# A change to a kernel

A Trainium2 kernel in raw Bass. Each change is traced through the code before it is run; then its result is given, and at the end why.

## The inputs

The reference program's inputs, by name, type and shape:

~~~text
x: float32 [32, 128, 128]
ctx_1024: float32 [32, 120, 128]
fside_BxSxS2_0: float32 [32, 128, 120]
mask_BxSxS2_ik1: int32 [32, 128, 120]
mask_1x1xSxS2_bk1: bool [1, 1, 128, 120]
g_xattn: float32 [2]
g_ffn: float32 [2]
L0_xattn_wq_k: float32 [128, 128]
L0_xattn_wq_b: float32 [128]
L0_xattn_wk_k: float32 [128, 128]
L0_xattn_wk_b: float32 [128]
L0_xattn_wv_k: float32 [128, 128]
L0_xattn_wv_b: float32 [128]
L0_xattn_wo_k: float32 [128, 128]
L0_xattn_wo_b: float32 [128]
L0_ffn_Wg: float32 [128, 8]
L0_ffn_W1: float32 [8, 128, 512]
L0_ffn_b1: float32 [8, 512]
L0_ffn_W2: float32 [8, 512, 128]
L0_ffn_b2: float32 [8, 128]
L1_xattn_w_q: float32 [128, 128]
L1_xattn_b_q: float32 [128]
L1_xattn_w_k: float32 [128, 128]
L1_xattn_b_k: float32 [128]
L1_xattn_w_v: float32 [128, 128]
L1_xattn_b_v: float32 [128]
L1_xattn_w_o: float32 [128, 128]
L1_xattn_b_o: float32 [128]
L1_ffn_Wg: float32 [8, 128]
L1_ffn_W1: float32 [8, 512, 128]
L1_ffn_b1: float32 [8, 512]
L1_ffn_Wo: float32 [128, 256]
L1_ffn_bo: float32 [128]
~~~

## The kernel

This version passes the check below. Parts that the changes do not touch are left out, as marked.

~~~python
from contextlib import ExitStack
import concourse.bass as bass
from concourse import mybir
B, S, S2, D = 32, 128, 120, 128
H = 16
DH = D // H
E = 8
HID0 = 512
HID1 = 256
TOPK = 2
TOKENS = B * S
CAP = -(-TOKENS * TOPK * 105 // (E * 100))
SLOTS = E * CAP
CB = 4
NCH = B // CB
CT = CB * S
CK = CB * S2
RING = 3
RING_Y = 8
PAIRS = H // 2
HALF = 64
SLOT_ROWS = 6 * DH
SPARE = HALF - SLOT_ROWS
EPS_LN = 1e-5
EPS_GATE = 1e-9
SCALE = 1.0 / float(DH) ** 0.5
NEG_ADD = -998244352.0
NEG_SET = -float(2 ** 100)
SKIP = float(2 ** 20)
ALU = mybir.AluOpType
ACT = mybir.ActivationFunctionType
# ... lines 32 to 37 left out
AX_X = mybir.AxisListType.X
RING_O = 8
RING_E = 4
NC0 = HID0 // 128
GW = 3 * 128
GROUPS = [(a, min(GW, CAP - a)) for a in range(0, CAP, GW)]
NG = len(GROUPS)
JOBS = [(e, a, w) for e in range(E) for a, w in GROUPS]
NJ = len(JOBS)
LAG_TURN, LAG_INV, LAG_ROWS, LAG_SUM, LAG_O = 3, 6, 8, 9, 11
ROUTE_STEPS = 26
WEIGH_STEPS = 17
PAIRS_E = E // 2
R_UP, R_SG, R_GA, R_ACC = 3, 3, 4, 3
UNITS = B * PAIRS_E
class Waits:
    def __init__(self, eng):
        self.eng, self.stood = eng, {}
    def wait_ge(self, sem, value):
        if value > self.stood.get(sem.name, 0):
            self.stood[sem.name] = value
            self.eng.wait_ge(sem, value)
def start_slot(P):
    return {1: 0, 2: 5}.get(P, 16 * (P - 2))
NEAR = dict(k_project=0, k_take=1, k_part0=1, k_left0=1, k_part1=2, k_left1=2, k_out=(1, 2, 3), k_fetch=12,
            stat=0, power=1, norm=3, turn=4, turned=5, bias=8,
            q_project=5, q_take=6, q_part0=6, q_left0=6, q_part1=7, q_left1=7, q_out=(6, 7, 8), q_fetch=12)
FAR = dict(k_project=0, k_take=1, k_part0=2, k_left0=3, k_part1=3, k_left1=4, k_out=(5, 7, 9), k_fetch=16,
           stat=0, power=1, norm=4, turn=12, turned=13, bias=14,
           q_project=16, q_take=17, q_part0=18, q_left0=19, q_part1=19, q_left1=20, q_out=(21, 23, 25), q_fetch=28)
def prep_at(P):
    return NEAR if P == 1 else FAR
POST = dict(stat=0, power=1, norm=4, turn=12, turned=13, gate=16, logits=17, top=18, one_hot=19, exp=20,
            ranks=23, take_ranks=24, positions=25, slots=27, send=28, weigh=24, add_bo=29)
def out_slot(c):
    return 4 * (CB * c + CB - 1) + LAG_O
OUT = dict(project=2, add=4)
def after_slot(j):
    return out_slot(j) + OUT["add"] + 1
SLOTS_MAIN = out_slot(NCH - 1) + 1
SLOTS_ALL = after_slot(NCH - 1) + POST["send"] + CB * TOPK + 1
def step_count(n, k):
    return n * ROUTE_STEPS + k if n < NCH else NCH * ROUTE_STEPS + (n - NCH) * WEIGH_STEPS + k
def flamingo(nc, t, out, scratch):
    top = ExitStack()
    def sem(name):
        return top.enter_context(nc.semaphore(name))
    def sems(name, n):
        return [sem(f"{name}{k}_") for k in range(n)]
    def sb(stack, name, shape, dt=F32):
        return stack.enter_context(nc.sbuf_tensor(name, shape, dt))
    x = sb(top, "x_rows", [S, B, D])
    ctxT = sb(top, "ctx_T", [D, B * S2])
    wq = sb(top, "wq", [D, 2, D])
    wk = sb(top, "wk", [D, 2, D])
    wv = sb(top, "wv", [D, 2, D])
    wo = sb(top, "wo", [D, 2, D])
    cols = sb(top, "bias_cols", [D, 4])
    bv = sb(top, "bv_rows", [S, 2, D])
    bo = sb(top, "bo_rows", [S, 2, D])
    tg_x = sb(top, "tanh_g_xattn", [S, 2])
# ... lines 99 to 110 left out
    rs = sb(top, "ln_rstd", [S, 2, 6, CB])
    slot_w = sb(top, "slot_weight", [S, TOPK, B])
    slot_put = sb(top, "slot_put", [S, TOPK, B], I32)
    slot_get = sb(top, "slot_get", [S, TOPK, B], I32)
    ps = top.enter_context(nc.psum_tensor("psum", [128, 8, 512], F32))
    v_rows = sb(top, "v_rows", [S2, 2, CB, D])
# ... lines 117 to 126 left out
    ix8 = sb(top, "r_index", [S, CB, E], U32)
    ixf = sb(top, "r_index_f", [S, TOPK, CB])
    oh = sb(top, "r_onehot", [S, TOPK, CB, E])
    oh_b = sb(top, "r_onehot_sum", [S, CB, E], BF16)
    run_b = sb(top, "r_running", [S, E], BF16)
    run_f = sb(top, "r_running_f", [S, E])
    tot_f = sb(top, "r_chunk_total", [S, E])
    prod = sb(top, "r_prod", [S, TOPK, CB, E])
    pos = sb(top, "r_pos", [S, TOPK, CB])
    keep = sb(top, "r_keep", [S, TOPK, CB])
    dest = sb(top, "r_dest", [S, TOPK, CB])
    tmp = sb(top, "r_tmp", [S, TOPK, CB])
    gate_e = sb(top, "r_gate", [S, 3, CB])
    class Attention:
        def __init__(self, stack, l):
            def buf(name, shape, dt=F32):
                return sb(stack, f"{name}{l}", shape, dt)
            self.neg = buf("neg_rows", [S, 2, CB, S2] if l == 0 else [S, 1, 1, S2], BF16)
            self.shift = buf("shift", [S, 2, H])
# ... lines 146 to 148 left out
            self.rden = buf("inverse_rows", [128, 2, S])
            self.expS = buf("exp", [S, RING_E, 4, S2])
            self.expT = buf("exp_T", [S2, 2, H, S])
            self.oT = buf("o_T", [128, RING_O, S])
# ... lines 153 to 171 left out
    feed = ExitStack()
    got = sb(feed, "got_rows", [128, RING_Y, TOPK, D])
    xTs = sb(feed, "xn_T_out", [D, CT])
    xT1 = sb(feed, "xn_T1", [D, 2, CT])
# ... lines 176 to 188 left out
    def laid(flat, dt, lo, n, width):
        return flat.bitcast(dt)[:, lo:lo + n * width].rearrange("p (s n) -> p s n", s=n)
    sg, ga, acc = (laid(q_flat, F32, lo * CT, n, CT) for lo, n in ((0, R_SG), (R_SG, R_GA), (R_SG + R_GA, R_ACC)))
    total, gT = (laid(k_flat, F32, lo * CT, 2, HID1) for lo in (2 * E + 4, 2 * E + 5))
    atts = (att0, att1)
    q_dram, k_dram = (scratch[n] for n in ("q", "k"))
    S_BANKS, T_BANKS, BANK_AV = (0, 1, 2), (3, 4), 5
    H_BANKS, TURN_BANKS, Y_BANKS = (0, 1, 2, 3), (4, 5), (6, 7)
    A_BANKS, B_BANKS = (0, 1, 2), (3, 4, 5)
# ... lines 198 to 207 left out
    mask_in, neg_done, group_in = sem("mask"), sem("neg"), sems("group", 2)
    score, row_max, exp_done, turned, taken_v, taken_a = sem("score"), sem("row_max"), sem("exp"), sem("exp_turned"), sem("exp_T_v"), sem("exp_T_a")
    inverse, inv_spread, inv_T, inv_rows, v_spread, av, o_T, mm_o, x_new = sem("inverse"), sem("spread_inv"), sem("inv_T"), sem("inv_rows"), sem("spread_v"), sem("av"), sem("o_T"), sem("out_project"), sem("x_new")
    mm_gate, mm_rank, rt, r_exp, zeroed, scatter = sem("gate_mm"), sem("rank_mm"), sem("r_step"), sem("r_exp"), sem("zero_slots"), sems("scatter", 2)
# ... lines 212 to 218 left out
    def wait_rows(on, c):
        if c == 0:
            on.wait_ge(ld_first, 96)
        else:
            on.wait_ge(ld_rows[min(c, 2) - 1], 32)
    def wait_x(on, l, c):
        if l == 0:
            wait_rows(on, c)
        else:
            on.wait_ge(combine, 2 * CB * (c + 1))
    def wait_y_out(on, upto):
        for k in range(NG):
            n = len([j for j in range(upto) if j % NG == k])
            on.wait_ge(y_out[k], 16 * n * (2 if k == NG - 1 else 1))
    def group_rows(n):
        full_, part_ = divmod(JOBS[n][2], 128)
        return full_, part_
    def wait_taken(on, G):
        if G < 0:
            return
        l, (u, r) = G // (4 * B), divmod(G % (4 * B), 4)
        if l == 0:
# ... lines 241 to 245 left out
    def ln_slot(who, n):
        return 0 if who == 0 else 1 + n % 2
    def split_of(k, C):
        width = CK if k else CT
        return full[:, k, 0:width], parts[:, k, :, 0:width], (k_out if k else q_out), (k_part if k else q_part), (k_left if k else q_left)
    def of_unit(w):
        i, p = divmod(w, PAIRS_E)
        c, b = divmod(i, CB)
        return i, c, b, p
    def row_behind(w, lag, at):
        i, p = divmod(w, PAIRS_E)
        return i - lag if p == at and 0 <= i - lag < B else None
    def tensor_program(pe):
        on = Waits(pe)
        turn_of = {"n": 0}
        emptied = [None, None]
        def misc(key, sem_, value):
# ... lines 263 to 267 left out
            bank_of[key] = 6 + k
            return ps[:, 6 + k, :]
        def turn_rows(who, n):
            bank = misc(("T", who, n), ln_Tout[who], n + 1)
            on.wait_ge(ld_first, 96)
            on.wait_ge(ln_norm[who], CB * (n + 1))
            for b in range(CB):
                ins = pe.transpose(bank[:, b * S:(b + 1) * S], xn[:, ln_slot(who, n), b, :], ident[:, :])
            ins.then_inc(ln_T[who], 1)
        def project_q(C):
            bank = misc(("q", C), q_proj, C + 1)
            on.wait_ge(ln_Tout[0], C + 1)
            pe.matmul(bank[:, 0:CT], wq[:, C // NCH, :], xnT[:, 0, :], start=True, stop=True).then_inc(mm_q, 1)
        def project_k(C):
            l, c = divmod(C, NCH)
            bank = misc(("k", C), k_proj, C + 1)
            wait_rows(on, c)
            on.wait_ge(ld_first, 96)
            pe.matmul(bank[:, 0:CK], wk[:, l, :], ctxT[:, c * CK:(c + 1) * CK], start=True, stop=True).then_inc(mm_k, 1)
# ... lines 287 to 309 left out
        def turn_exps(l, i, r):
            G = 4 * (l * B + i) + r
            on.wait_ge(exp_done, G + 1)
            wait_taken(on, G - 2)
            for u in range(4):
                ins = pe.transpose(ps[0:S2, T_BANKS[G % 2], u * S:(u + 1) * S], atts[l].expS[:, G % RING_E, u, :], ident[:, :])
            ins.then_inc(turned, 1)
        def weighted_sums(l, i):
            U, k2 = l * B + i, i % 2
# ... lines 319 to 328 left out
        def turn_inverse(l, i):
            U = l * B + i
            bank = misc(("i", U), inv_rows, U + 1)
            on.wait_ge(inv_spread, U + 1)
            pe.matmul(bank[:, 0:S], atts[l].invs[:, i % 2].rearrange("p h d -> p (h d)"), ident[:, :], start=True, stop=True).then_inc(inv_T, 1)
        def out_project(l, c):
            C = l * NCH + c
            bank = misc(("o", C), x_new, C + 1)
            on.wait_ge(o_T, CB * (C + 1))
            for b in range(CB):
                ins = pe.matmul(bank[:, b * D:(b + 1) * D], atts[l].oT[:, (CB * c + b) % RING_O, :], wo[:, l, :], start=True, stop=True)
            ins.then_inc(mm_o, 1)
        def gate_logits(n):
            bank = misc(("gate", n), rt, step_count(n, 1))
            on.wait_ge(ln_Tout[1], n + 1)
            for b in range(CB):
                ins = pe.matmul(bank[:, b * E:(b + 1) * E], xnT[:, 1, b * S:(b + 1) * S], wg[:, n // NCH, :], start=True, stop=True)
            ins.then_inc(mm_gate, 1)
        def ranks(n):
            bank = misc(("rank", n), rt, step_count(n, 10))
            on.wait_ge(run0, 2)
            on.wait_ge(rt, step_count(n, 8))
            for b in range(CB):
                srcs = [(tri_b, oh_b[:, b, :])] + [(ones_b, oh_b[:, j, :]) for j in range(b)] + [(ones_b, run_b[:, :])]
                for s_, (lhs, rhs) in enumerate(srcs):
                    ins = pe.matmul(bank[:, b * E:(b + 1) * E], lhs, rhs, start=(s_ == 0), stop=(s_ == len(srcs) - 1))
            ins.then_inc(mm_rank, 1)
        def behind(l, s):
            for P in range(1, NCH + 2):
                o, at = s - start_slot(P), prep_at(P)
                if o == at["k_project"] and (l == 0 or 1 < P < NCH):
                    project_k(l * NCH + P)
                if o == at["turn"] and P < NCH:
                    turn_rows(0, l * NCH + P)
                if o == at["q_project"] and P < NCH:
                    project_q(l * NCH + P)
            for j in range(NCH):
                o, n = s - after_slot(j), l * NCH + j
                if s - out_slot(j) == OUT["project"]:
                    out_project(l, j)
                if o == POST["turn"]:
                    turn_rows(1, n)
                if o == POST["gate"]:
                    gate_logits(n)
                if o == POST["ranks"] and l == 0:
                    ranks(n)
        def attention(l):
            if l == 0:
                project_k(0)
            turn_rows(0, l * NCH)
            project_q(l * NCH)
            if l == 0:
                project_v(0)
            for s in range(SLOTS_MAIN):
                i, r = divmod(s, 4)
                if i < B:
                    scores(l, i, r)
                if 0 <= s - LAG_TURN < 4 * B:
                    turn_exps(l, *divmod(s - LAG_TURN, 4))
                if (s - LAG_ROWS) % 4 == 0 and 0 <= s - LAG_ROWS < 4 * B:
                    turn_inverse(l, (s - LAG_ROWS) // 4)
                if (s - LAG_SUM) % 4 == 0 and 0 <= s - LAG_SUM < 4 * B:
                    weighted_sums(l, (s - LAG_SUM) // 4)
                if s % 16 == 12 and s // 16 + 1 < NCH:
                    project_v(l * NCH + s // 16 + 1)
                behind(l, s)
# ... lines 395 to 455 left out
        def turn1(i):
            bank = misc(("turn", i), f_gT, i + 1)
            on.wait_ge(f_total, i + 1)
            for hc in range(2):
                ins = pe.transpose(bank[:, hc * S:(hc + 1) * S], total[:, i % 2, hc * 128:(hc + 1) * 128], ident[:, :])
            ins.then_inc(f_turn, 1)
        def down1(i):
            bank = misc(("down", i), f_x, i + 1)
            on.wait_ge(f_gT, i + 1)
            on.wait_ge(ld_f1, 32)
            for hc in range(2):
                ins = pe.matmul(bank[:, 0:D], gT[:, i % 2, hc * S:(hc + 1) * S], vo[:, hc, :], start=(hc == 0), stop=(hc == 1))
            ins.then_inc(f_out, 1)
# ... lines 469 to 476 left out
        attention(0)
        for s in range(SLOTS_MAIN, SLOTS_ALL):
            behind(0, s)
        experts0()
        attention(1)
        for s in range(SLOTS_MAIN, SLOTS_ALL):
            behind(1, s)
            expert1(s - SLOTS_MAIN)
        for w in range(SLOTS_ALL - SLOTS_MAIN, UNITS + 2 * PAIRS_E):
            expert1(w)
    def scalar_program(act):
        on = Waits(act)
        def take_turned(who, n):
            on.wait_ge(ln_T[who], n + 1)
            if who == 0:
                on.wait_ge(mm_q, n)
            else:
                on.wait_ge(mm_gate, n)
            if who and n >= NCH:
                on.wait_ge(not_last_done, 1)
                on.wait_ge(xT_out, 16 * (n - NCH))
                act.activation(xTs[:, :], ps[:, bank_of[("T", who, n)], :], ACT.Identity, bias=ident[:, D - 1:D], scale=not_last[:, 0:1]).then_inc(f_xT, 1)
            act.copy(xnT[:, who, :], ps[:, bank_of[("T", who, n)], :]).then_inc(ln_Tout[who], 1)
        def take_projected(k, C):
            l = C // NCH
            f, p, dram_out, part, left = split_of(k, C)
            on.wait_ge(mm_k if k else mm_q, C + 1)
            on.wait_ge(cols_done, 2)
            on.wait_ge(left, 2 * C)
            act.activation(f, ps[:, bank_of[("k" if k else "q", C)], 0:CK if k else CT], ACT.Identity, bias=cols[:, 2 * l + k:2 * l + k + 1],
                           scale=1.0 if k else SCALE).then_inc(k_proj if k else q_proj, 1)
        def part0(k, C):
            f, p, dram_out, part, left = split_of(k, C)
            on.wait_ge(k_proj if k else q_proj, C + 1)
            on.wait_ge(dram_out, 48 * C)
            act.copy(p[:, 0, :], f).then_inc(part, 1)
        def make_gates():
            on.wait_ge(ld_w, 128)
            act.activation(tg_x[:, :], g_in[:, 0:2], ACT.Tanh).then_inc(tanh_done, 1)
            act.activation(tg_f[:, :], g_in[:, 2:4], ACT.Tanh).then_inc(tanh_done, 1)
        def exps(l, i, r):
            U = l * B + i
            G = 4 * U + r
            on.wait_ge(row_max, G + 1)
            on.wait_ge(turned, G - RING_E + 1)
            on.wait_ge(inverse, U - 1)
            for u in range(4):
# ... lines 524 to 527 left out
        def take_exps(l, i, r):
            U = l * B + i
            on.wait_ge(turned, 4 * U + r + 1)
            on.wait_ge(av, U - 1)
            act.copy(atts[l].expT[:, i % 2, 4 * r:4 * r + 4, :], ps[0:S2, T_BANKS[(4 * U + r) % 2], :].rearrange("p (h q) -> p h q", h=4)).then_inc(taken_a, 1)
        def take_inverse(l, i):
            U = l * B + i
            on.wait_ge(inv_T, U + 1)
            on.wait_ge(o_T, U - 1)
            act.copy(atts[l].rden[:, i % 2, :], ps[:, bank_of[("i", U)], 0:S]).then_inc(inv_rows, 1)
        def early(l, s):
            if (s - LAG_ROWS) % 4 == 1 and 0 < s - LAG_ROWS < 4 * B:
                take_inverse(l, (s - LAG_ROWS) // 4)
            for P in range(1, NCH + 2):
                o, C, at = s - start_slot(P), l * NCH + P, prep_at(P)
                if (l == 0 or 1 < P < NCH) and o == at["k_take"]:
                    take_projected(1, C)
                if P < NCH and o == at["turned"]:
                    take_turned(0, C)
                if P < NCH and o == at["q_take"]:
                    take_projected(0, C)
            for j in range(NCH):
                if s - after_slot(j) == POST["turned"]:
                    take_turned(1, l * NCH + j)
        def behind(l, s):
            for P in range(1, NCH + 2):
                o, C, at = s - start_slot(P), l * NCH + P, prep_at(P)
                if (l == 0 or 1 < P < NCH) and o == at["k_part0"]:
                    part0(1, C)
                if P < NCH and o == at["q_part0"]:
                    part0(0, C)
            for j in range(NCH):
                o, n = s - after_slot(j), l * NCH + j
                if l == 0 and o == POST["exp"]:
                    on.wait_ge(rt, step_count(n, 7))
                    act.activation(gate_e[:, 1, :], gate_e[:, 0, :], ACT.Exp).then_inc(r_exp, 1)
                if l == 1 and o == POST["exp"]:
                    on.wait_ge(rt, step_count(n, 8))
                    act.activation(cw[:, 1], cw[:, 0], ACT.Exp).then_inc(c_exp, 1)
                    act.activation(csum[:, 1, :], csum[:, 0, :], ACT.Exp).then_inc(c_exp, 1)
        def attention(l):
            if l == 0:
                take_projected(1, 0)
                part0(1, 0)
            take_turned(0, l * NCH)
            if l == 0:
                make_gates()
            take_projected(0, l * NCH)
            part0(0, l * NCH)
            for s in range(SLOTS_MAIN):
                i, r = divmod(s, 4)
                early(l, s)
                if l == 1 and r == (LAG_TURN + 3) % 4 and 0 <= s - LAG_TURN < 4 * B:
                    take_exps(l, *divmod(s - LAG_TURN, 4))
                if i < B:
                    exps(l, i, r)
                behind(l, s)
        def e_high(n):
            w = JOBS[n][2]
            on.wait_ge(e_T, n + 1)
            on.wait_ge(e_up, NC0 * (n - 1))
            act.copy(xeh[:, n % 2, 0:w], ps[:, TURN_BANKS[n % 2], 0:w]).then_inc(e_T_high, 1)
        def e_gelus(n):
            e_, a, w = JOBS[n]
            on.wait_ge(ld_w2, 32)
            on.wait_ge(e_down, n - 1)
            for q in range(NC0):
                on.wait_ge(e_up, NC0 * n + q + 1)
                act.activation(hT[:, n % 2, q, 0:w], ps[:, H_BANKS[q], 0:w], ACT.Gelu_apprx_tanh, bias=b1[:, e_, q:q + 1]).then_inc(e_gelu, 1)
        def experts0():
            e_high(0)
            for n in range(NJ):
                if n + 1 < NJ:
                    e_high(n + 1)
                e_gelus(n)
        def high_weights(e_):
            on.wait_ge(score, 8 * B)
            on.wait_ge(f_less, e_ + 1)
            on.wait_ge(ld_b1, 16 * E)
            act.copy(vh[:, e_, :], vw[:, e_, :]).then_inc(f_wh, 1)
        def high_rows(c):
            on.wait_ge(xT_in[c % 2], 16 * (c // 2 + 1))
            on.wait_ge(f_up, 2 * PAIRS_E * CB * (c - 1))
            act.copy(xh[:, c % 2, :], xT1[:, c % 2, :]).then_inc(f_xh, 1)
        def expert1(w):
# ... lines 613 to 628 left out
            if i_turn is not None:
                on.wait_ge(f_turn, i_turn + 1)
                on.wait_ge(f_out, i_turn - 1)
                act.copy(gT[:, i_turn % 2, :], ps[:, bank_of[("turn", i_turn)], 0:2 * S]).then_inc(f_gT, 1)
        attention(0)
        for s in range(SLOTS_MAIN, SLOTS_ALL):
            early(0, s)
            behind(0, s)
        experts0()
        attention(1)
        for s in range(SLOTS_MAIN, SLOTS_ALL):
            early(1, s)
            behind(1, s)
            expert1(s - SLOTS_MAIN)
        for w in range(SLOTS_ALL - SLOTS_MAIN, UNITS + 2 * PAIRS_E):
            expert1(w)
    def vector_program(dve):
        on = Waits(dve)
        def stat_rows(who, n, l, c):
            st, m_v = stats[:, who], mv[:, who]
            if who == 0:
                wait_x(on, l, c)
            else:
                on.wait_ge(x_new, l * NCH + c + 1)
            on.wait_ge(ln_aggr[who], CB * n)
            for b in range(CB):
                dve.bn_stats(st[:, b, :], x[:, c * CB + b, :]).then_inc(ln_stats[who], 1)
            on.wait_ge(ln_stats[who], CB * (n + 1))
            on.wait_ge(ln_norm[who], CB * n)
            for b in range(CB):
                dve.bn_aggr(m_v[:, b, :], st[:, b, :]).then_inc(ln_aggr[who], 1)
        def take_v(C):
            l = C // NCH
            on.wait_ge(mm_v, C + 1)
            on.wait_ge(v_spread, CB * (C - 1))
            dve.tensor_tensor(v_rows[:, C % 2], ps[0:S2, bank_of[("v", C)], :].rearrange("p (b d) -> p b d", b=CB),
                              bv[0:S2, l:l + 1, :].broadcast_to([S2, CB, D]), ALU.add).then_inc(v_done, 1)
        def maxima(l, i, r):
            U = l * B + i
            G = 4 * U + r
            on.wait_ge(score, G + 1)
            on.wait_ge(exp_done, 4 * (U - 1))
            dve.tensor_reduce(atts[l].shift[:, i % 2, 4 * r:4 * r + 4], ps[:, S_BANKS[G % 3], 0:4 * S2].rearrange("p (h k) -> p h k", h=4),
                              AX_X, ALU.max, negate=True).then_inc(row_max, 1)
        def take_exps(l, i, r):
            U, (c, b) = l * B + i, divmod(i, CB)
            dst, src = atts[l].expT[:, i % 2, 4 * r:4 * r + 4, :], ps[0:S2, T_BANKS[(4 * U + r) % 2], :].rearrange("p (h q) -> p h q", h=4)
            on.wait_ge(turned, 4 * U + r + 1)
            on.wait_ge(av, U - 1)
            if l == 0:
# ... lines 679 to 682 left out
        def invert(l, i):
            U = l * B + i
            on.wait_ge(exp_done, 4 * U + 4)
            dve.reciprocal(atts[l].inv[:, i % 2, :], atts[l].den[:, i % 2, :]).then_inc(inverse, 1)
        def spread_inverse(l, i):
            U = l * B + i
            on.wait_ge(inverse, U + 1)
            on.wait_ge(inv_T, U - 1)
            dve.tensor_copy(atts[l].invs[:, i % 2], atts[l].inv[:, i % 2, :].rearrange("p (h o) -> p h o", o=1).broadcast_to([S, H, DH])).then_inc(inv_spread, 1)
        def scale(l, i):
            U = l * B + i
            on.wait_ge(av, U + 1)
            on.wait_ge(mm_o, l * NCH + i // CB - 1)
            on.wait_ge(inv_rows, U + 1)
            dve.tensor_tensor(atts[l].oT[:, i % RING_O, :], ps[:, BANK_AV, 0:S], atts[l].rden[:, i % 2, :], ALU.mult).then_inc(o_T, 1)
        def add_out(l, c):
            C = l * NCH + c
            xs = x[:, c * CB:(c + 1) * CB, :]
            on.wait_ge(mm_o, C + 1)
            on.wait_ge(x_bias, CB * (C + 1))
            dve.scalar_tensor_tensor(xs, ps[:, bank_of[("o", C)], :].rearrange("p (b d) -> p b d", b=CB), tg_x[:, l:l + 1], xs, ALU.mult, ALU.add).then_inc(x_new, 1)
        def take_logits(n):
            on.wait_ge(mm_gate, n + 1)
            on.wait_ge(rt, step_count(n, 0))
            dve.tensor_copy(lg[:], ps[:, bank_of[("gate", n)], 0:CB * E].rearrange("p (b e) -> p b e", b=CB)).then_inc(rt, 1)
        def top_two(n):
            on.wait_ge(rt, step_count(n, 1))
            for b in range(CB):
                ins = dve.max(mx8[:, b, :], lg[:, b, :])
            ins.then_inc(rt, 1)
            on.wait_ge(rt, step_count(n, 2))
            for b in range(CB):
                ins = dve.max_index(ix8[:, b, :], mx8[:, b, :], lg[:, b, :])
            ins.then_inc(rt, 1)
        def one_hot(n):
            on.wait_ge(rt, step_count(n, 3))
            dve.tensor_copy(ixf[:], ix8[:, :, 0:TOPK].rearrange("p b k -> p k b")).then_inc(rt, 1)
            on.wait_ge(rt, step_count(n, 4))
            on.wait_ge(ld_w, 128)
            for j in range(TOPK):
                dve.tensor_tensor(oh[:, j], iota8[:].rearrange("p (o e) -> p o e", o=1).broadcast_to([S, CB, E]),
                                  ixf[:, j, :].rearrange("p (b o) -> p b o", o=1).broadcast_to([S, CB, E]), ALU.is_equal).then_inc(rt, 1)
        def choose_sum(n):
            dve.tensor_tensor(gate_e[:, 0, :], mx8[:, :, 1], mx8[:, :, 0], ALU.subtract).then_inc(rt, 1)
            on.wait_ge(rt, step_count(n, 6))
            dve.tensor_tensor(oh_b[:], oh[:, 0], oh[:, 1], ALU.add).then_inc(rt, 1)
        def take_ranks(n):
            on.wait_ge(mm_rank, n + 1)
            for j in range(TOPK):
                dve.tensor_tensor(prod[:, j], oh[:, j], ps[:, bank_of[("rank", n)], 0:CB * E].rearrange("p (b e) -> p b e", b=CB), ALU.mult).then_inc(rt, 1)
        def positions(n):
            on.wait_ge(rt, step_count(n, 10))
            dve.tensor_reduce(pos[:], prod[:], AX_X, ALU.add).then_inc(rt, 1)
            dve.tensor_reduce(tot_f[:], oh_b[:].rearrange("p b e -> p e b"), AX_X, ALU.add).then_inc(rt, 1)
            on.wait_ge(r_exp, n + 1)
            dve.tensor_scalar(gate_e[:, 2, :], gate_e[:, 1, :], 1.0, None, ALU.add).then_inc(rt, 1)
            on.wait_ge(rt, step_count(n, 11))
            dve.tensor_scalar(keep[:], pos[:], float(CAP), None, ALU.is_lt).then_inc(rt, 1)
            dve.scalar_tensor_tensor(dest[:], ixf[:], float(CAP), pos[:], ALU.mult, ALU.add).then_inc(rt, 1)
            on.wait_ge(rt, step_count(n, 12))
            dve.tensor_tensor(run_f[:], run_f[:], tot_f[:], ALU.add).then_inc(rt, 1)
            on.wait_ge(rt, step_count(n, 13))
            dve.reciprocal(gate_e[:, 0, :], gate_e[:, 2, :]).then_inc(rt, 1)
        def top_exponents(c):
            n = NCH + c
            dve.tensor_tensor(cw[:, 0], lg[:], mx8[:, :, 0:1].broadcast_to([S, CB, E]), ALU.subtract).then_inc(rt, 1)
            on.wait_ge(rt, step_count(n, 0))
            dve.tensor_tensor(csum[:, 0, :], mx8[:, :, 1], mx8[:, :, 0], ALU.subtract).then_inc(rt, 1)
        def combination(c):
            n = NCH + c
            second = csum[:, 1, :].rearrange("p (b o) -> p b o", o=1).broadcast_to([S, CB, E])
            inverse = csum[:, 3, :].rearrange("p (b o) -> p b o", o=1).broadcast_to([S, CB, E])
            on.wait_ge(c_exp, 2 * c + 2)
            dve.tensor_reduce(csum[:, 2, :], cw[:, 1], AX_X, ALU.add).then_inc(rt, 1)
            on.wait_ge(rt, step_count(n, 9))
            dve.scalar_tensor_tensor(csum[:, 2, :], csum[:, 2, :], EPS_GATE, csum[:, 1, :], ALU.mult, ALU.add).then_inc(rt, 1)
            on.wait_ge(rt, step_count(n, 10))
            dve.tensor_scalar(csum[:, 2, :], csum[:, 2, :], 1.0, None, ALU.add).then_inc(rt, 1)
            on.wait_ge(rt, step_count(n, 11))
            dve.reciprocal(csum[:, 3, :], csum[:, 2, :]).then_inc(rt, 1)
            dve.tensor_tensor(cw[:, 2], oh[:, 1], second, ALU.mult).then_inc(rt, 1)
            on.wait_ge(rt, step_count(n, 13))
            dve.tensor_tensor(cw[:, 3], cw[:, 2], oh[:, 0], ALU.add).then_inc(rt, 1)
            on.wait_ge(rt, step_count(n, 14))
            dve.tensor_tensor(comb[:, c], cw[:, 3], inverse, ALU.mult).then_inc(rt, 1)
            on.wait_ge(rt, step_count(n, 15))
            dve.tensor_reduce(csum[:, 0, :], comb[:, c], AX_X, ALU.add).then_inc(rt, 1)
        def add_y(i):
            on.wait_ge(gather[i % RING_Y], 32 * (i // RING_Y + 1))
            dve.scalar_tensor_tensor(x[:, i, :], got[:, i % RING_Y, 0, :], slot_w[:, 0, i:i + 1], x[:, i, :], ALU.mult, ALU.add).then_inc(combine, 1)
            on.wait_ge(combine, 2 * i + 1)
            dve.scalar_tensor_tensor(x[:, i, :], got[:, i % RING_Y, 1, :], slot_w[:, 1, i:i + 1], x[:, i, :], ALU.mult, ALU.add).then_inc(combine, 1)
        def early(l, s):
            if 0 < s < 16 * NCH and s % 16 == 13 and s // 16 + 1 < NCH:
                take_v(l * NCH + s // 16 + 1)
            for c in range(NCH):
                if s - out_slot(c) == OUT["add"]:
                    add_out(l, c)
                if s - after_slot(c) == POST["logits"]:
                    take_logits(l * NCH + c)
                if l == 0 and s - after_slot(c) == POST["take_ranks"]:
                    take_ranks(c)
        def behind(l, s):
            for P in range(1, NCH):
                o, C, at = s - start_slot(P), l * NCH + P, prep_at(P)
                if l == 1 and P == 2 and -5 <= o < -1:
                    add_y(CB * P + o + 5)
                if l == 1 and P > 2 and o in (-8, -6, -4, -2):
                    add_y(CB * P + (o + 8) // 2)
                if o == at["stat"]:
                    stat_rows(0, C, l, P)
            for j in range(NCH):
                o, n = s - after_slot(j), l * NCH + j
                if o == POST["stat"]:
                    stat_rows(1, n, l, j)
                if o == POST["top"]:
                    top_two(n)
                if o == POST["one_hot"]:
                    one_hot(n)
                    if l == 0:
                        choose_sum(n)
                    else:
                        top_exponents(j)
                if l == 0:
                    if o == POST["positions"]:
                        positions(n)
                else:
                    if o == POST["weigh"]:
                        combination(j)
        def attention(l):
            for s in range(SLOTS_MAIN):
                i, r = divmod(s, 4)
                early(l, s)
                if i < B:
                    maxima(l, i, r)
                if (s - LAG_INV) % 4 == 0 and 0 <= s - LAG_INV < 4 * B:
                    invert(l, (s - LAG_INV) // 4)
                if 0 <= s - LAG_TURN < 4 * B and (l == 0 or (s - LAG_TURN) % 4 < 3):
                    take_exps(l, *divmod(s - LAG_TURN, 4))
                if (s - LAG_INV) % 4 == 0 and 0 <= s - LAG_INV < 4 * B:
                    spread_inverse(l, (s - LAG_INV) // 4)
                if (s - LAG_O) % 4 == 0 and 0 <= s - LAG_O < 4 * B:
                    scale(l, (s - LAG_O) // 4)
                behind(l, s)
        def split_low0(e_):
            on.wait_ge(ld_e[min(e_, 1)], 32)
            on.wait_ge(e_up, NC0 * NG * (e_ - 1))
            dve.tensor_copy(w1h[:, e_ % 2], w1[:, e_]).then_inc(e_w, 1)
            on.wait_ge(e_w, 2 * e_ + 1)
            dve.tensor_tensor(w1l[:, e_ % 2], w1[:, e_], w1h[:, e_ % 2].bitcast(F32), ALU.subtract).then_inc(e_w, 1)
        def e_low(n):
            w = JOBS[n][2]
            on.wait_ge(e_T_high, n + 1)
            dve.tensor_tensor(xel[:, n % 2, 0:w], ps[:, TURN_BANKS[n % 2], 0:w], xeh[:, n % 2, 0:w].bitcast(F32), ALU.subtract).then_inc(e_T_low, 1)
# ... lines 837 to 858 left out
        def low_weights(e_):
            on.wait_ge(f_wh, e_ + 1)
            dve.tensor_tensor(vl[:, e_, :], vw[:, e_, :], vh[:, e_, :].bitcast(F32), ALU.subtract).then_inc(f_wl, 1)
        def low_rows(c):
            on.wait_ge(f_xh, c + 1)
            dve.tensor_tensor(xl[:, c % 2, :], xT1[:, c % 2, :], xh[:, c % 2, :].bitcast(F32), ALU.subtract).then_inc(f_xl, 1)
        def take_out(i):
            on.wait_ge(f_out, i + 1)
            on.wait_ge(rt, step_count(NCH + i // CB, WEIGH_STEPS))
            dve.scalar_tensor_tensor(x[:, i, :], ps[:, bank_of[("down", i)], 0:D], tg_f[:, 1:2], x[:, i, :], ALU.mult, ALU.add).then_inc(f_x, 1)
# ... lines 869 to 907 left out
        attention(0)
        for s in range(SLOTS_MAIN, SLOTS_ALL):
            early(0, s)
            behind(0, s)
# ... lines 912 to 920 left out
        attention(1)
        for s in range(SLOTS_MAIN, SLOTS_ALL):
            early(1, s)
            behind(1, s)
            expert1(s - SLOTS_MAIN)
        for w in range(SLOTS_ALL - SLOTS_MAIN, UNITS + 2 * PAIRS_E):
            expert1(w)
    def gpsimd_program(pool):
        on = Waits(pool)
        def clear_ring(r):
            pool.memset(kop[:, r].rearrange("p a b c -> p (a b c)").bitcast(U32), 0).then_inc(kop_zero, 1)
        def powers(who, n):
            r_s, m_v = rs[:, who], mv[:, who]
            on.wait_ge(const, 1)
            on.wait_ge(ln_aggr[who], CB * (n + 1))
            on.wait_ge(ln_norm[who], CB * n)
            pool.tensor_scalar(r_s[:, 4, :], m_v[:, :, 1], EPS_LN, None, ALU.add).then_inc(ln_pow[who], 1)
            on.wait_ge(ln_pow[who], 2 * n + 1)
            pool.tensor_tensor(r_s[:, 0, :], r_s[:, 4, :], half_c[:, :], ALU.pow).then_inc(ln_pow[who], 1)
            y, t_, r, m_r = (r_s[:, j, :] for j in range(4))
            on.wait_ge(ln_pow[who], 2 * n + 2)
            pool.tensor_tensor(t_, y, y, ALU.mult).then_inc(ln_rstd[who], 1)
            on.wait_ge(ln_rstd[who], 6 * n + 1)
            pool.tensor_tensor(t_, r_s[:, 4, :], t_, ALU.mult).then_inc(ln_rstd[who], 1)
            on.wait_ge(ln_rstd[who], 6 * n + 2)
            pool.tensor_scalar(t_, t_, -0.5, 1.5, ALU.mult, ALU.add).then_inc(ln_rstd[who], 1)
            on.wait_ge(ln_rstd[who], 6 * n + 3)
            pool.tensor_tensor(r, t_, y, ALU.mult).then_inc(ln_rstd[who], 1)
            on.wait_ge(ln_rstd[who], 6 * n + 4)
            pool.tensor_scalar(t_, m_v[:, :, 0], -1.0, None, ALU.mult).then_inc(ln_rstd[who], 1)
            on.wait_ge(ln_rstd[who], 6 * n + 5)
            pool.tensor_tensor(m_r, t_, r, ALU.mult).then_inc(ln_rstd[who], 1)
        def normalise_rows(who, n, c):
            slot, r_s = ln_slot(who, n), rs[:, who]
            on.wait_ge(ln_rstd[who], 6 * (n + 1))
            if who == 0:
                on.wait_ge(ln_T[0], n)
            elif n < NCH:
                on.wait_ge(scatter[n % 2], 128 * (n // 2))
            else:
                on.wait_ge(scatter[n % 2], 128 * (NCH // 2))
                on.wait_ge(ln_T[1], n - 1)
            for b in range(CB):
                pool.tensor_scalar(xn[:, slot, b, :], x[:, c * CB + b, :], r_s[:, 2, b:b + 1], r_s[:, 3, b:b + 1], ALU.mult, ALU.add).then_inc(ln_norm[who], 1)
# ... lines 965 to 971 left out
        def left0(k, C):
            f, p, dram_out, part, left = split_of(k, C)
            on.wait_ge(part, 2 * C + 1)
            pool.tensor_tensor(f, f, p[:, 0, :], ALU.subtract).then_inc(left, 1)
        def part1(k, C):
            f, p, dram_out, part, left = split_of(k, C)
            on.wait_ge(left, 2 * C + 1)
            pool.tensor_copy(p[:, 1, :], f).then_inc(part, 1)
        def left1(k, C):
            f, p, dram_out, part, left = split_of(k, C)
            on.wait_ge(part, 2 * C + 2)
            pool.tensor_tensor(p[:, 2, :], f, p[:, 1, :], ALU.subtract).then_inc(left, 1)
        def add_bias(C):
            l, c = divmod(C, NCH)
            on.wait_ge(ln_norm[0], CB * (C + 1))
            on.wait_ge(bo_done, 2)
            for b in range(CB):
                pool.tensor_tensor(x[:, c * CB + b, :], x[:, c * CB + b, :], bo[:, l, :], ALU.add).then_inc(x_bias, 1)
        def masks(c):
            on.wait_ge(mask_in, 16 * (c + 1))
            on.wait_ge(score, 16 * (c - 1))
            pool.tensor_scalar(att0.neg[:, c % 2], att0.m_in[:], -NEG_ADD, NEG_ADD, ALU.mult, ALU.add).then_inc(neg_done, 1)
        def one_mask():
            on.wait_ge(mask_in, 16 * (NCH + 1))
            pool.tensor_scalar(att1.neg[:, 0, 0, :], att1.m_in[:], NEG_SET, None, ALU.mult).then_inc(neg_done, 1)
        def slots(n):
            sl = slice(n * CB, (n + 1) * CB)
            on.wait_ge(rt, step_count(n, 17))
            pool.tensor_scalar(slot_get[:, :, sl], dest[:], float(SLOTS - 1), None, ALU.min).then_inc(rt, 1)
            pool.tensor_scalar(tmp[:], keep[:], -SKIP, SKIP, ALU.mult, ALU.add).then_inc(rt, 1)
            pool.tensor_copy(run_b[:], run_f[:]).then_inc(rt, 1)
            pool.tensor_tensor(gate_e[:, 1, :], gate_e[:, 1, :], gate_e[:, 0, :], ALU.mult).then_inc(rt, 1)
            on.wait_ge(rt, step_count(n, 19))
            pool.tensor_tensor(tmp[:], dest[:], tmp[:], ALU.add).then_inc(rt, 1)
            on.wait_ge(rt, step_count(n, 22))
            pool.tensor_copy(slot_put[:, :, sl], tmp[:]).then_inc(rt, 1)
            on.wait_ge(rt, step_count(n, 23))
            pool.tensor_scalar(tmp[:], keep[:], tg_f[:, 0:1], None, ALU.mult).then_inc(rt, 1)
            on.wait_ge(rt, step_count(n, 24))
            for j in range(TOPK):
                pool.tensor_tensor(slot_w[:, j, sl], gate_e[:, j, :], tmp[:, j, :], ALU.mult).then_inc(rt, 1)
        def send(c, m):
            b, j = divmod(m, TOPK)
            on.wait_ge(rt, step_count(c, 23))
            on.wait_ge(zeroed, 16 * -(-SLOTS // 1024))
            pool.indirect_dma_start(scratch["xe"][:, :], bass.IndirectOffsetOnAxis(slot_put[:, j, c * CB + b:c * CB + b + 1], 0),
                                    xn[:, ln_slot(1, c), b, :], None, bounds_check=SLOTS - 1, oob_is_err=False).then_inc(scatter[c % 2], 16)
        def add_bo(c):
            n = NCH + c
            on.wait_ge(rt, step_count(n, 16))
            on.wait_ge(ln_norm[1], CB * (n + 1))
            on.wait_ge(vbo_done, 1)
            xs = x[:, c * CB:(c + 1) * CB, :]
            pool.tensor_tensor(bo_part[:], vbo[:].rearrange("p (o d) -> p o d", o=1).broadcast_to([S, CB, D]),
                               csum[:, 0, :].rearrange("p (b o) -> p b o", o=1).broadcast_to([S, CB, D]), ALU.mult).then_inc(bo_part_done, 1)
            on.wait_ge(bo_part_done, c + 1)
            pool.tensor_tensor(xs, xs, bo_part[:], ALU.add).then_inc(rt, 1)
        def bring(i, j):
            wait_y_out(on, NJ)
            on.wait_ge(rt, step_count(NCH - 1, ROUTE_STEPS))
            on.wait_ge(combine, 2 * (i - RING_Y) + 2)
            pool.indirect_dma_start(got[:, i % RING_Y, j, :], None, scratch["y"][:, :], bass.IndirectOffsetOnAxis(slot_get[:, j, i:i + 1], 0),
                                    bounds_check=SLOTS - 1, oob_is_err=True).then_inc(gather[i % RING_Y], 16)
        def behind(l, s):
            for P in range(1, NCH + 2):
                o, C, at = s - start_slot(P), l * NCH + P, prep_at(P)
                ahead = 16 if P == 3 else 22
                if l == 1 and 2 < P < NCH and 0 <= o + ahead < TOPK * CB:
                    bring(CB * P + (o + ahead) // 2, o % 2)
                if l == 0 or 1 < P < NCH:
                    if o == at["k_left0"]:
                        left0(1, C)
                    if o == at["k_part1"]:
                        part1(1, C)
                    if o == at["k_left1"]:
                        left1(1, C)
                if P < NCH:
                    if o == at["power"]:
                        powers(0, C)
                    if o == at["norm"]:
                        normalise_rows(0, C, P)
                    if o == at["q_left0"]:
                        left0(0, C)
                    if o == at["q_part1"]:
                        part1(0, C)
                    if o == at["q_left1"]:
                        left1(0, C)
                    if o == at["bias"]:
                        add_bias(C)
            if l == 1 and s % 8 == 4 and s // 8 < E:
                less_last(s // 8)
            if l == 0 and s == 0:
                clear_ring(2)
            if l == 0 and s % 16 == 2 and s // 16 + 1 < NCH:
                masks(s // 16 + 1)
            for j in range(NCH):
                o = s - after_slot(j)
                if o == POST["power"]:
                    powers(1, l * NCH + j)
                if o == POST["norm"]:
                    normalise_rows(1, l * NCH + j, j)
                if l == 0 and o == POST["slots"]:
                    slots(j)
                if l == 1 and o == POST["add_bo"]:
                    add_bo(j)
                if l == 0 and 0 <= o - POST["send"] < CB * TOPK:
                    send(j, o - POST["send"])
        def attention(l):
            for s in range(SLOTS_MAIN):
                i, r = divmod(s, 4)
                if r == 0 and 0 <= i - 1 < B:
                    spread_v(l, i - 1)
                behind(l, s)
        def less_last(e_):
            on.wait_ge(ld_f1, 32)
            on.wait_ge(ld_last[e_ % 2], 16 * (e_ // 2 + 1))
            pool.tensor_tensor(vw[:, e_, :], vw[:, e_, :], vlast[:, e_ % 2, :], ALU.subtract).then_inc(f_less, 1)
        def expert1(w):
            i, c, b, p = of_unit(w)
            if w >= UNITS:
                return
            if p > 0:
                m = (PAIRS_E - 1) * i + p - 1
                on.wait_ge(f_gated, 2 * w + 2)
                on.wait_ge(f_sum, m)
                pool.tensor_tensor(acc[:, i % R_ACC, :], acc[:, i % R_ACC, :], ga[:, m % R_GA, :], ALU.add).then_inc(f_sum, 1)
            if p == PAIRS_E - 1:
# ... lines 1099 to 1115 left out
        attention(0)
        for s in range(SLOTS_MAIN, SLOTS_ALL):
            behind(0, s)
        one_mask()
# ... lines 1120 to 1134 left out
        attention(1)
        for s in range(SLOTS_MAIN, SLOTS_ALL):
            behind(1, s)
            expert1(s - SLOTS_MAIN)
        for w in range(SLOTS_ALL - SLOTS_MAIN, UNITS + 2 * PAIRS_E):
            expert1(w)
    def sync_program(sp):
        on = Waits(sp)
        def load_rows(k, c0, c1):
            sp.dma_start(x[:, c0 * CB:c1 * CB, :], t["x"][:, c0 * CB:c1 * CB, :]).then_inc(ld_rows[k], 16)
            sp.dma_start(ctxT[:, c0 * CK:c1 * CK], t["ctxT"][:, c0 * CK:c1 * CK]).then_inc(ld_rows[k], 16)
        def clear_spares(n):
            for r in range(RING):
                for i in range(2):
                    sp.dma_start(qop[HALF * i + SLOT_ROWS:HALF * (i + 1), r, :, :], t["zeros"]).then_inc(spare_in, 16)
# ... lines 1150 to 1166 left out
        def ring_free(C):
            on.wait_ge(score, 16 * (C - RING + 1))
# ... lines 1169 to 1184 left out
        def load_masks(c):
            sl = slice(c * CB, (c + 1) * CB)
            on.wait_ge(neg_done, c)
            sp.dma_start(att0.m_in[:], t["mask0"][:, sl, :]).then_inc(mask_in, 16)
        def load_group(c):
            on.wait_ge(taken_v, 4 * CB * (c - 1))
            sp.dma_start(att0.gT[:, c % 2], t["groupT"][:, c * CB:(c + 1) * CB, :]).then_inc(group_in[c % 2], 16)
        def zero_slots(k):
            flat = scratch["xe"].rearrange("n d -> (n d)")
            at = k * 128 * 1024
            w = min(1024, (SLOTS * D - at) // 128)
            sp.dma_start(flat[at:at + w * 128].rearrange("(p n) -> p n", p=128), t["zero_rows"][:, 0:w]).then_inc(zeroed, 16)
        def last_row(e_):
            on.wait_ge(f_less, e_ - 1)
            sp.dma_start(vlast[:, e_ % 2, :], t["f1_w1"][D - 1, e_].partition_broadcast(D)).then_inc(ld_last[e_ % 2], 16)
        def bias_row(e_):
            on.wait_ge(f_less, e_ + 1)
            sp.dma_start(vw[D - 1:D, e_, :], t["f1_b1"][e_:e_ + 1, :]).then_inc(ld_b1, 16)
        def send_xT(c):
            on.wait_ge(f_xT, c + 1)
            sp.dma_start(scratch["xT"][c], xTs[:, :]).then_inc(xT_out, 16)
        def fetch_xT(c):
            on.wait_ge(xT_out, 16 * (c + 1))
            on.wait_ge(f_xh, c - 1)
            on.wait_ge(f_xl, c - 1)
            sp.dma_start(xT1[:, c % 2, :], scratch["xT"][c]).then_inc(xT_in[c % 2], 16)
        def behind(l, s):
            for c in range(NCH):
                if l == 1 and s - after_slot(c) == POST["turned"] + 1:
                    send_xT(c)
                    if c < 2:
                        fetch_xT(c)
            if l == 0 and s == 0:
                load_rows(1, 2, NCH)
            if l == 0 and s >= 16 and s - 16 < -(-SLOTS // 1024):
                zero_slots(s - 16)
            for P in range(1, NCH + 2):
                o, C, at = s - start_slot(P), l * NCH + P, prep_at(P)
                with_k, with_q = l == 0 or 1 < P < NCH, P < NCH
                if with_k and o in at["k_out"]:
                    parts_out(1, C, at["k_out"].index(o))
                if with_q and o in at["q_out"]:
                    parts_out(0, C, at["q_out"].index(o))
                if with_q and o == at["q_fetch"]:
                    fetch_q(C)
                if with_k and o == at["k_fetch"]:
                    fetch_k(C)
            if l == 0 and s // 16 + 1 < NCH:
                if s == 0:
                    load_masks(1)
                if s % 16 == 6 and s // 16 + 2 < NCH:
                    load_masks(s // 16 + 2)
                if s % 16 == 12:
                    load_group(s // 16 + 1)
            if l == 1 and s % 8 == 0 and 0 < s // 8 <= E:
                bias_row(s // 8 - 1)
                if s // 8 + 1 < E:
                    last_row(s // 8 + 1)
        def store(i, n):
            on.wait_ge(f_x, i + n)
            sp.dma_start(out[:, i:i + n, :], x[:, i:i + n, :]).then_inc(out_sem, 16)
        def expert1(w):
            c, at = divmod(w, PAIRS_E * CB)
            if at == 8 and c + 2 < NCH:
                fetch_xT(c + 2)
            if at == 12 and c > 0:
                store((c - 1) * CB, CB)
        def attention(l):
            for s in range(SLOTS_MAIN):
                behind(l, s)
# ... lines 1255 to 1303 left out
        attention(0)
        for s in range(SLOTS_MAIN, SLOTS_ALL):
            behind(0, s)
        experts0()
# ... lines 1308 to 1318 left out
        attention(1)
        for s in range(SLOTS_MAIN, SLOTS_ALL):
            behind(1, s)
            expert1(s - SLOTS_MAIN)
        for w in range(SLOTS_ALL - SLOTS_MAIN, UNITS):
            expert1(w)
        for i in range(B - CB, B):
# ... lines 1326 to 1335 left out
def kernel(**inputs):
# ... lines 1337 to 1346 left out
    arrays = {
# ... lines 1348 to 1371 left out
        "iota8": c(np.tile(np.arange(E), (128, 1))).astype(f),
# ... lines 1373 to 1376 left out
    t = {k: nc.dram_tensor(f"in_{k}", v.shape, mb.dt.from_np(v.dtype), kind="ExternalInput").ap() for k, v in arrays.items()}
    out = nc.dram_tensor("out_x", (S, B, D), F32, kind="ExternalOutput").ap()
    scratch = {
        "q": nc.dram_tensor("scratch_q", (NCH, D, 6, CT), BF16, kind="Internal").ap(),
        "k": nc.dram_tensor("scratch_k", (NCH, D, 6, CK), BF16, kind="Internal").ap(),
        "xe": nc.dram_tensor("scratch_xe", (SLOTS, D), F32, kind="Internal").ap(),
        "xT": nc.dram_tensor("scratch_xT", (NCH, D, CT), F32, kind="Internal").ap(),
        "y": nc.dram_tensor("scratch_y", (SLOTS, D), F32, kind="Internal").ap(),
    }
    flamingo(nc, t, out, scratch)
    r = run_bass_kernel_spmd(nc, [{f"in_{k}": v for k, v in arrays.items()}], core_ids=[0])
    return c(r.results[0]["out_x"].transpose(1, 0, 2))
~~~

## The check

Each version is built for the chip and then run in the instruction-level simulator with its race detector on. The run must end, and the outputs must be finite and agree with the reference within bounds. A version can fail by a data race, a semaphore race, a deadlock, NaN or inf, wrong values, a read of memory that it has not written, or a refusal by the build. The simulator fills memory that was never written with NaN and refuses most reads of bytes that still belong to an earlier tile.

## Change 1, to the kernel above

~~~diff
--- before.py
+++ after.py
@@ -69,13 +69,17 @@
     return NEAR if P == 1 else FAR
 POST = dict(stat=0, power=1, norm=4, turn=12, turned=13, gate=16, logits=17, top=18, one_hot=19, exp=20,
             ranks=23, take_ranks=24, positions=25, slots=27, send=28, weigh=24, add_bo=29)
+TIGHT = dict(stat=0, power=1, norm=4, turn=7, turned=8, gate=11, logits=12, top=12, one_hot=13, exp=14,
+             ranks=16, take_ranks=17, positions=17, slots=18, send=19, weigh=17, add_bo=20)
+def post_at(j):
+    return POST if j < 5 else TIGHT
 def out_slot(c):
     return 4 * (CB * c + CB - 1) + LAG_O
 OUT = dict(project=2, add=4)
 def after_slot(j):
     return out_slot(j) + OUT["add"] + 1
 SLOTS_MAIN = out_slot(NCH - 1) + 1
-SLOTS_ALL = after_slot(NCH - 1) + POST["send"] + CB * TOPK + 1
+SLOTS_ALL = after_slot(NCH - 1) + TIGHT["send"] + CB * TOPK + 1
 def step_count(n, k):
     return n * ROUTE_STEPS + k if n < NCH else NCH * ROUTE_STEPS + (n - NCH) * WEIGH_STEPS + k
 def flamingo(nc, t, out, scratch):
@@ -366,11 +370,11 @@
                 o, n = s - after_slot(j), l * NCH + j
                 if s - out_slot(j) == OUT["project"]:
                     out_project(l, j)
-                if o == POST["turn"]:
+                if o == post_at(j)["turn"]:
                     turn_rows(1, n)
-                if o == POST["gate"]:
+                if o == post_at(j)["gate"]:
                     gate_logits(n)
-                if o == POST["ranks"] and l == 0:
+                if o == post_at(j)["ranks"] and l == 0:
                     ranks(n)
         def attention(l):
             if l == 0:
@@ -547,7 +551,7 @@
                 if P < NCH and o == at["q_take"]:
                     take_projected(0, C)
             for j in range(NCH):
-                if s - after_slot(j) == POST["turned"]:
+                if s - after_slot(j) == post_at(j)["turned"]:
                     take_turned(1, l * NCH + j)
         def behind(l, s):
             for P in range(1, NCH + 2):
@@ -558,10 +562,10 @@
                     part0(0, C)
             for j in range(NCH):
                 o, n = s - after_slot(j), l * NCH + j
-                if l == 0 and o == POST["exp"]:
+                if l == 0 and o == post_at(j)["exp"]:
                     on.wait_ge(rt, step_count(n, 7))
                     act.activation(gate_e[:, 1, :], gate_e[:, 0, :], ACT.Exp).then_inc(r_exp, 1)
-                if l == 1 and o == POST["exp"]:
+                if l == 1 and o == post_at(j)["exp"]:
                     on.wait_ge(rt, step_count(n, 8))
                     act.activation(cw[:, 1], cw[:, 0], ACT.Exp).then_inc(c_exp, 1)
                     act.activation(csum[:, 1, :], csum[:, 0, :], ACT.Exp).then_inc(c_exp, 1)
@@ -778,9 +782,9 @@
             for c in range(NCH):
                 if s - out_slot(c) == OUT["add"]:
                     add_out(l, c)
-                if s - after_slot(c) == POST["logits"]:
+                if s - after_slot(c) == post_at(c)["logits"]:
                     take_logits(l * NCH + c)
-                if l == 0 and s - after_slot(c) == POST["take_ranks"]:
+                if l == 0 and s - after_slot(c) == post_at(c)["take_ranks"]:
                     take_ranks(c)
         def behind(l, s):
             for P in range(1, NCH):
@@ -793,21 +797,21 @@
                     stat_rows(0, C, l, P)
             for j in range(NCH):
                 o, n = s - after_slot(j), l * NCH + j
-                if o == POST["stat"]:
+                if o == post_at(j)["stat"]:
                     stat_rows(1, n, l, j)
-                if o == POST["top"]:
+                if o == post_at(j)["top"]:
                     top_two(n)
-                if o == POST["one_hot"]:
+                if o == post_at(j)["one_hot"]:
                     one_hot(n)
                     if l == 0:
                         choose_sum(n)
                     else:
                         top_exponents(j)
                 if l == 0:
-                    if o == POST["positions"]:
+                    if o == post_at(j)["positions"]:
                         positions(n)
                 else:
-                    if o == POST["weigh"]:
+                    if o == post_at(j)["weigh"]:
                         combination(j)
         def attention(l):
             for s in range(SLOTS_MAIN):
@@ -1066,16 +1070,16 @@
                 masks(s // 16 + 1)
             for j in range(NCH):
                 o = s - after_slot(j)
-                if o == POST["power"]:
+                if o == post_at(j)["power"]:
                     powers(1, l * NCH + j)
-                if o == POST["norm"]:
+                if o == post_at(j)["norm"]:
                     normalise_rows(1, l * NCH + j, j)
-                if l == 0 and o == POST["slots"]:
+                if l == 0 and o == post_at(j)["slots"]:
                     slots(j)
-                if l == 1 and o == POST["add_bo"]:
+                if l == 1 and o == post_at(j)["add_bo"]:
                     add_bo(j)
-                if l == 0 and 0 <= o - POST["send"] < CB * TOPK:
-                    send(j, o - POST["send"])
+                if l == 0 and 0 <= o - post_at(j)["send"] < CB * TOPK:
+                    send(j, o - post_at(j)["send"])
         def attention(l):
             for s in range(SLOTS_MAIN):
                 i, r = divmod(s, 4)
@@ -1210,7 +1214,7 @@
             sp.dma_start(xT1[:, c % 2, :], scratch["xT"][c]).then_inc(xT_in[c % 2], 16)
         def behind(l, s):
             for c in range(NCH):
-                if l == 1 and s - after_slot(c) == POST["turned"] + 1:
+                if l == 1 and s - after_slot(c) == post_at(c)["turned"] + 1:
                     send_xT(c)
                     if c < 2:
                         fetch_xT(c)
~~~

### Trace

1. The hunks, in order.
 - Constants: adds `TIGHT` and `post_at(j)` (`POST` for j<5, `TIGHT` for 5 to 7). `SLOTS_ALL` now ends with `TIGHT["send"]`.
 - Tensor: `turn_rows(1,n)`, `gate_logits`, `ranks` move. They use PSUM banks 6/7 through `misc`, `xnT[:,1]`, and `ln_T`, `mm_gate`, `mm_rank`.
 - Scalar: `take_turned(1,..)` and both exps move (`xnT`, `xTs`, `gate_e`, `cw`, `csum`).
 - Vector: logits, top, one-hot, ranks, positions and combination move (`rt`).
 - Pool: slots, `add_bo`, `send` move (`xn`, `slot_put`, `bo_part`, `scatter`).
 - Sync: `send_xT` moves. No buffer, shape, operand or wait is altered.

2. Slot numbers. `out_slot(c)` = 16c+23, `after_slot(j)` = 16j+28, `SLOTS_MAIN` = 136.
 - Chunk 4 (base 92): norm 96, turn 104, gate 108, logits 109, one-hot 111, exp 112, ranks 115, positions 117, slots 119, send 120..127; weigh 116, add_bo 121.
 - Chunk 5 (base 108): norm 112, turn 115, turned 116, gate 119, logits and top 120, one-hot 121, exp 122, ranks 124, take_ranks and positions 125, slots 126, send 127..134; weigh 125, add_bo 128.
 - Chunk 6 (base 124): turn 131, gate 135, logits 136, slots 142, add_bo 144.
 - Chunk 7 (base 140): norm 144, turn 147, gate 151, logits 152, slots 158, send 159..166, add_bo 160.

3. Does the shorter `SLOTS_ALL` cut an event off? It is 140+19+8+1 = 168, so the last s is 167, and the last send is at 166. Preparation ends earlier: P=7 `q_fetch` 80+28 = 108, P=8 `k_fetch` 96+16 = 112. `expert1` resumes at w = 32 where the slot loop stops at w = 31. Nothing is lost.

4. Steps that now share a slot. Logits and top share 12: `take_logits` is in `early`, `top_two` in `behind`, so the vector queue has them in the needed order. Likewise `take_ranks` is early and `positions` behind. `positions` waits `r_exp >= n+1`, from scalar slot 122 for chunk 5, which waits `rt` step 7 from vector slot 121. No cycle.

5. Can `rt` counts mix between chunks? In layer 0 a chunk counts 1, 3, 6, 8, 10, 17 on the vector engine, then nine from `slots`, giving 26. `take_logits(5)` waits `step_count(5, 0)` = 130, so every chunk 4 increment has landed first. `slots(4)` is at pool slot 119, before vector slot 120. `slots(5)` at 126 precedes logits 136; `slots(6)` at 142 precedes 152. Hence `lg`, `mx8`, `prod`, `gate_e`, `tmp`, `dest` and `run_b` are not overwritten while chunk 4 still reads them.

6. Layer 1 has an inversion: `take_logits(13)` at vector slot 120 waits `step_count(13, 0)`, whose last increment is `add_bo(4)` at pool slot 121. Slots are not barriers, so the question is whether the pool can reach 121 while the vector queue stands at 120.
 - `add_bo(4)` waits `rt` step 16 of chunk 12: `combination(4)`, vector slot 116, already passed.
 - It waits `ln_norm[1]` from pool slot 96.
 - Ahead of it stands `spread_v(1, 29)` at pool slot 120; its body is left out. The values it needs come from `take_v` at vector slot 109. Even if it needed the weighted sum of row 28, that is at tensor slot 121, ahead of `behind`, and needs exps taken by slot 117 and `scale(27)` at vector slot 119.
 - `bring` and the preparations for P=7 have ended by slot 108.
 The printed lines give no path back to vector slot 120, so the wait is met.

7. Does the tensor queue block first in that window? `misc` is partly left out; its visible part gives banks 6 and 7, with `emptied` holding one entry per bank. Layer 1 order: turn5 115, inverse27 116, gate5 119, inverse28 120, out6 121. `out_project(6)` needs gate5's bank, emptied at vector 120, so it hangs on `add_bo(4)`. All that `add_bo(4)` needs lies ahead of it in the tensor queue, the weighted sum at 121 included. It closes.

8. Layer 0 bank order: inverse26 112, rank4 and turn5 at 115, inverse27 116, gate5 119, inverse28 120, out6 121, inverse29 and rank5 at 124, inverse30 128, turn6 131, inverse31 132, gate6 135. inverse27 follows rank4's bank, freed by `take_ranks(4)`, first in vector slot 116 and waiting only `mm_rank`. gate5 follows turn5, freed at scalar 116. rank5 follows out6, freed at vector 123. turn6 follows rank5, freed at 125. Each release comes from work already issued.

9. Is `xnT[:,1]` overwritten too early? `take_turned(1,5)` waits `mm_gate >= 5`, met by gate4 at 108. In layer 1 it also waits `xT_out >= 80`; `send_xT(4)` is at sync slot 106. For chunk 6 the wait is 96, from `send_xT(5)` at 117, before scalar slot 132.

10. `xn` slots are `1 + n % 2`. Chunk 6 normalises at 128 and waits `scatter[0] >= 384`, that is chunks 0, 2 and 4; chunk 4's last send is issued at 127, earlier in the pool queue. Chunk 7 at 144 waits `scatter[1] >= 384`, with chunk 5 sent by 134. At s=127 chunks 4 and 5 both send, on different semaphores and different slots. Every indirect DMA is awaited at its full count of 16, as the Trainium skill's DMA page on bandwidth and descriptors asks.

11. `bo_part` and `csum[:,0]`: `add_bo(5)` waits step 16 of chunk 13, which follows `take_logits(13)`, which followed the final `rt` increment of `add_bo(4)`. `top_exponents(5)` rewrites `csum[:,0]` under the same chain. `combination(5)` at 125 waits `c_exp >= 12` from scalar slot 122.

12. `ranks(5)` waits `rt` step 8, so `oh_b` is complete; `run_b` came from `slots(4)`. The vector engine takes the rank bank only after `mm_rank`, which is carried by the last matmul. The PSUM page's bank collision rule is met by those waits.

13. The expert overlap: the bodies of `expert1` and `ups1` are partly left out. turn7 now sits at w=11 rather than w=16 and needs pool `norm` at 144, behind pool units up to w=7, which wait `f_gated` = 2w+2. Tensor units up to w=10 are issued by then, so three units of margin remain. Logits 7 at w=16 needs `add_bo(6)` at w=8, against 21 and 17 before: more margin. `add_bo(7)` at w=24 waits `combination(7)` at w=21. No printed line closes a cycle.

14. Weighing: data hazards remain under counted waits. The riskiest change is `take_logits(13)` standing one slot ahead of `add_bo(4)`; it is closed by `on.wait_ge(rt, step_count(n, 16))`, met at vector slot 116. Left-out expert lags leave a small chance of deadlock. The forecast is a pass.

Verdict before the run: it passes the check (chance of passing: 85 in 100).

### Result

The version passed the check. It also gave the right result on a Trainium2 chip.

## Why change 1 passed

A near version deadlocked:

~~~text
DeadlockException: Deadlock detected!
simulate(): machine quiescent with 47 timeline(s) still parked — deadlock:
  core 0 I-10299: parked on SemWait { wait: SyncWait { sync_type: semaphore, id: 149, ant_name: Some("score"), wait_mode: sem_ge_imm, wait_value: Some(115), wait_reg: None }, receive_overhead_ns: 7 }
  core 0 I-13360: parked on SemWait { wait: SyncWait { sync_type: semaphore, id: 170, ant_name: Some("scatter1_"), wait_mode: sem_ge_imm, wait_value: Some(256), wait_reg: None }, receive_overhead_ns: 35 }
[cut]
~~~

From that version to this one:

~~~diff
--- before.py
+++ after.py
@@ -70,6 +70,6 @@
 POST = dict(stat=0, power=1, norm=4, turn=12, turned=13, gate=16, logits=17, top=18, one_hot=19, exp=20,
             ranks=23, take_ranks=24, positions=25, slots=27, send=28, weigh=24, add_bo=29)
-TIGHT = dict(stat=0, power=1, norm=2, turn=5, turned=6, gate=9, logits=10, top=10, one_hot=11, exp=12,
-             ranks=14, take_ranks=15, positions=15, slots=16, send=17, weigh=15, add_bo=18)
+TIGHT = dict(stat=0, power=1, norm=4, turn=7, turned=8, gate=11, logits=12, top=12, one_hot=13, exp=14,
+             ranks=16, take_ranks=17, positions=17, slots=18, send=19, weigh=17, add_bo=20)
 def post_at(j):
     return POST if j < 5 else TIGHT
~~~

The easiest place to break was the Pool queue, which carries both `normalise_rows` and `send`. For layer 0, `on.wait_ge(scatter[n % 2], 128 * (n // 2))` makes the normalisation of chunk 5 wait for scatter1_ at 256, all eight sends of each of chunks 1 and 3. Chunk 3 keeps `POST`: base 76, sends at slots 104 to 111. With `norm=4` chunk 5 normalises at 108+4 = 112, after the last send has been issued. Chunk 6 is as close: chunk 4 sends until 127 and norm is at 128.

The near version's `norm=2` puts chunk 5's norm at 110. The send of slot 111 then stands behind a wait that needs it, on the same in-order queue. The message names that wait: scatter1_ at 256. Likely the other parked wait follows from it: with `turn=5`, `turn_rows(1, n)` stands in the tensor queue at slot 113, waiting for `ln_norm`. The scores of slot 114 are never issued, so `maxima` waits for score at 115. The rule comes from the code and the message: an increment must be issued before a wait for it on the same queue.

The trace in hindsight. Step 10 decided it, but only in part: it closed the `scatter` wait for chunks 6 (127 before 128) and 7, and did not recount chunk 5 against chunk 3, 111 before 112, the wait that parked the near version. Step 14 named `take_logits(13)` as the riskiest change, where no printed deadlock arose. Step 6 is false in "needs exps taken by slot 117": row 28's last quarter in layer 1 is turned at slot 118 and taken by the scalar engine at 118, still ahead of the weighted sum at tensor slot 121. Steps 3 and 8 overlook P=9, which `range(1, NCH + 2)` reaches in layer 0: its `k_fetch` stands at 112+16 = 128, not 112, and `project_k(9)` takes a bank at tensor slot 112, between inverse26 and rank4. Both conclusions stand, since 128 is before 167 and the bank pairs that step 8 names come later in the order. Steps 6, 7 and 13 rested on left-out lines (`spread_v`, `misc`, `expert1`); the pass settles their deadlock doubts for this version.

To carry over. When a step table is tightened for only some chunks of an in-order queue, compare each changed wait's slot with the last increment it needs on that queue, above all at the boundary where a tight chunk waits for one still on the loose table.
